# A change to a kernel

A Trainium2 kernel in raw Bass. Each change is traced through the code before it is run; then its result is given, and at the end why.

## The inputs

From the reference program:

~~~python
kernel_name = 'mk_macaron_d1_jaxref_r8_9536fc'
_drawn_inputs = setup_inputs
def setup_inputs(seed: int=0):
    np.random.seed(seed)
    _w = jnp.asarray
    def _L0_attn_setup():
        import jax, jax.numpy as jnp
        import numpy as np
        B, T, D, S = (8, 512, 256, 128)
        def _layernorm(x, gamma, beta, eps=1e-05):
            mu = jnp.mean(x, axis=-1, keepdims=True)
            var = jnp.var(x, axis=-1, keepdims=True)
            return (x - mu) * jax.lax.rsqrt(var + eps) * gamma + beta
        key = jax.random.key(seed)
        ks = jax.random.split(key, 9)
        sd = 0.02
        return {'x': jax.random.normal(ks[0], (B, T, D), dtype=jnp.float32), 'gamma': jnp.ones((D,), dtype=jnp.float32), 'beta': jnp.zeros((D,), dtype=jnp.float32), 'W_in': jax.random.normal(ks[1], (D, 3 * S), dtype=jnp.float32) * sd, 'b_in': jnp.zeros((3 * S,), dtype=jnp.float32), 'W_out': jax.random.normal(ks[2], (S, D), dtype=jnp.float32) * sd, 'b_out': jnp.zeros((D,), dtype=jnp.float32), 'W_skip': jax.random.normal(ks[3], (D, D), dtype=jnp.float32) * sd, 'b_skip': jnp.zeros((D,), dtype=jnp.float32)}
    _L0_attn_in = _L0_attn_setup()
    def _L0_ffn_setup():
        import jax, jax.numpy as jnp
        import numpy as np
        import math
        N_EMBD = 256
        N_HEAD = 16
        HEAD_DIM = N_EMBD // N_HEAD
        B, T = (2, 256)
        key = jax.random.key(seed)
        k1, k2, k3 = jax.random.split(key, 3)
        x = jax.random.normal(k1, (B, T, N_EMBD), dtype=jnp.float32)
        W_gate = jax.random.normal(k2, (N_HEAD, N_EMBD), dtype=jnp.float32) * 0.02
        W_qkv = jax.random.normal(k3, (3 * N_EMBD, N_EMBD), dtype=jnp.float32) * 0.02
        return {'x': x, 'W_gate': W_gate, 'W_qkv': W_qkv}
    _L0_ffn_in = _L0_ffn_setup()
    _d = {'L0_attn_x': _L0_attn_in['x'], 'L0_attn_gamma': _L0_attn_in['gamma'], 'L0_attn_beta': _L0_attn_in['beta'], 'L0_attn_W_in': _L0_attn_in['W_in'], 'L0_attn_b_in': _L0_attn_in['b_in'], 'L0_attn_W_out': _L0_attn_in['W_out'], 'L0_attn_b_out': _L0_attn_in['b_out'], 'L0_attn_W_skip': _L0_attn_in['W_skip'], 'L0_attn_b_skip': _L0_attn_in['b_skip'], 'L0_ffn_W_gate': _L0_ffn_in['W_gate'], 'L0_ffn_W_qkv': _L0_ffn_in['W_qkv']}
    _x0 = _d['L0_attn_x']
    _d['L0_attn_x'] = jax.random.normal(jax.random.fold_in(jax.random.key(seed), 1), (1, 2048, 256), dtype=_x0.dtype)
    del _x0
    return _d
def setup_inputs(seed=0):
    import zlib
    import numpy as np
    out = dict(_drawn_inputs(seed))
    spreads = {'L0_attn_gamma': (1.0, 0.6),
     'L0_attn_beta': (0.0, 0.8),
     'L0_attn_b_in': (0.0, 0.8),
     'L0_attn_b_out': (0.0, 0.1),
     'L0_attn_b_skip': (0.0, 0.1)}
    factors = {'L0_attn_W_in': 3.771,
     'L0_attn_W_out': 3.696,
     'L0_ffn_W_gate': 4.967,
     'L0_ffn_W_qkv': 4.142}
    for name, (base, spread) in spreads.items():
        noise = np.random.default_rng([zlib.crc32(name.encode()), seed]).standard_normal(out[name].shape)
        drawn = base * np.exp(spread * noise) if base else spread * noise
        out[name] = jnp.asarray(drawn.astype(out[name].dtype))
    for name, factor in factors.items():
        out[name] = (out[name] * factor).astype(out[name].dtype)
    return out
~~~

## The kernel

This version passes the check below. Parts that the changes do not touch are left out, as marked.

~~~python
import concourse.bass as bass
from concourse import mybir
from contextlib import ExitStack
T = 2048
D = 256
H = 16
HD = D // H
S = 128
P = 128
EPS = 1e-5
NT = T // P
QW = 512
NCH = T // QW
TC = QW // P
GH = 4
NG = H // GH
NU = NCH * NG
UW = GH * QW
DC = D // P
VW = 32
LAG = 2
RING = 3
TAIL = 3
SCALE = 1.0 / HD ** 0.5
NEG = -1e30
Q_PART = (0, 0, 0, 1, 1, 2)
K_PART = (0, 1, 2, 0, 1, 0)
KQ = HD * len(Q_PART)
KM = KQ + 2
def key_tiles(c):
    return TC * (c + 1)
def slots(c):
    return 2 * key_tiles(c)
def max_banks(c):
    return GH * TC * c + GH // 2 * 5
def before(of, c):
    return NG * sum(of(i) for i in range(c))
KT_ALL, SLOT_ALL, MB_ALL = (before(f, NCH) for f in (key_tiles, slots, max_banks))
def max_pieces(c):
    banks = []
    for hh in range(GH):
        for i in range(TC):
            for cc in range(c):
                banks.append([(hh, i, cc * QW, QW, 0, cc)])
    k0 = c * QW
    for hh in range(0, GH, 2):
        for h in (hh, hh + 1):
            banks.append([(h, 0, k0, P, 0, c), (h, 2, k0, 3 * P, P, c)])
            banks.append([(h, 3, k0, 4 * P, 0, c)])
        banks.append([(hh, 1, k0, 2 * P, 0, c), (hh + 1, 1, k0, 2 * P, 2 * P, c)])
    assert len(banks) == max_banks(c)
    return banks
def spread(steps, fills, tail):
    out, total, done, put = [], sum(s[2] for s in steps), 0, 0
    n = max(0, fills - tail)
    for s in steps:
        out.append(s)
        done += s[2]
        while put < n and put < n * done / total:
            out.append(("max", put, 0))
            put += 1
    while put < fills:
        out.append(("max", put, 0))
        put += 1
    return out
def unit_steps(c, mc, with_row):
    steps = []
    n = key_tiles(c)
# ... lines 69 to 78 left out
def ring(steps):
    return [a if kind == "max" else kind for kind, a, _ in steps if kind in ("max", "row")]
def key_tile(c, j):
    return (TC * c + j, j) if j < TC else (j - TC, 0)
def ahead(l, c, hf):
    if hf == 0:
        return l, c, LAG
    if c < NCH - 1:
        return l, c + 1, 0
    return (l + 1, 0, 0) if l == 0 else None
def pair_steps(l, c, hf, last):
    nxt = ahead(l, c, hf)
    return unit_steps(c, nxt and nxt[1], not last)
def pairs():
    return [(2 * NCH * l + 2 * c + hf, l, c, hf) for l in range(2) for c in range(NCH) for hf in range(2)]
def side_work():
    side = {b: [] for b in range(4 * NCH)}
    side[0] = [("norm", 0, 0), ("turn", 0, 0), ("norm", 0, 1), ("heads", 0, 0), ("turn", 0, 1),
               ("keys", 0, 0), ("heads", 0, 1), ("norm", 0, 2), ("keys", 0, 1)]
    side[1] += [("turn", 0, 2), ("heads", 0, 2), ("norm", 0, 3)]
    side[2] += [("keys", 0, 2)]
    side[3] += [("turn", 0, 3), ("heads", 0, 3)]
    side[4] += [("keys", 0, 3)]
    for c in range(NCH):
        side[2 * c + 3] += [("norms", 0, c)]
        b = side[2 * c + 4]
        if c:
            b += [("turn", 1, c - 1)]
        b += [("turns", 0, c), ("gates", 0, c)]
        if c:
            b += [("heads", 1, c - 1)]
        b += [("branch", 0, c), ("norm", 1, c)]
        if c:
            side[2 * c + 5] = [("keys", 1, c - 1)] + side[2 * c + 5]
    last = NCH - 1
    side[2 * last + 6] += [("turn", 1, last), ("heads", 1, last)]
    side[2 * last + 7] += [("keys", 1, last)]
    return side
SIDE = side_work()
ORDER = [s for b in sorted(SIDE) for s in SIDE[b]]
def norm_number(l, c):
    n = 0
    for kind, ll, cc in ORDER:
        if kind == "norm":
            if (ll, cc) == (l, c):
                return n
            n += 1
        elif kind == "norms":
            n += 2
    raise ValueError(l, c)
def branch_number(c):
    n = 0
    for kind, _, cc in ORDER:
        if kind == "norms":
            if cc == c:
                return n
            n += 2
        n += kind == "norm"
    raise ValueError(c)
def macaron_block(nc, x, gamma, beta, w_in, b_in, w_out, b_out, w_skip, b_skip, w_gate, w_qkv, out):
    f32, bf16 = mybir.dt.float32, mybir.dt.bfloat16
    ALU, ACT, AX = mybir.AluOpType, mybir.ActivationFunctionType, mybir.AxisListType.X
    q_scratch = nc.dram_tensor("q_scratch", (2 * NCH, 3, DC, P, QW), bf16, kind="Internal").ap()
    ctx = ExitStack()
    with ctx:
        def sb(name, shape, dt=f32):
            return ctx.enter_context(nc.sbuf_tensor(name, shape, dt))
        def pb(name, shape, dt=f32):
            return ctx.enter_context(nc.psum_tensor(name, shape, dt))
        def sem(name):
            return ctx.enter_context(nc.semaphore(name))
        x_sb = sb("x_sb", [P, NT, D])
        wqkv_n = sb("wqkv_n", [P, 6, D])
        wg_n = sb("wg_n", [H, D])
# ... lines 153 to 160 left out
        b_out_r = sb("b_out_r", [P, D])
        b_skip_r = sb("b_skip_r", [P, D])
        b_sum = sb("b_sum", [P, D])
        ident = sb("ident", [P, P])
        ident_b = sb("ident_b", [P, P], bf16)
        half = sb("half", [P, TC])
        mask_qk = sb("mask_qk", [P, P], bf16)
        rank = sb("rank", [P, TC, H])
        stats = sb("stats", [P, TC, 6])
        mv = sb("mv", [P, TC, 2])
        var = sb("var", [P, TC])
        rstd = sb("rstd", [P, TC])
        u = sb("u", [P, TC, D])
        u1 = sb("u1", [P, TC, D])
# ... lines 175 to 186 left out
        kv = sb("kv", [P, TC, 2 * HD])
        k_rest = sb("k_rest", [P, TC, HD])
        k_rows = sb("k_rows", [P, TC, P], bf16)
        k_tl = sb("k_tl", [P, 2, T], bf16)
        v_l = sb("v_l", [P, 2, NT, VW])
        q_part = sb("q_part", [P, 3, DC, QW], bf16)
        q_rest = sb("q_rest", [P, DC, QW])
        q_t = sb("q_t", [P, NU * UW], bf16)
        mxp = sb("mxp", [P, GH * TC, NCH])
# ... lines 196 to 212 left out
        ps_x = [pb(f"ps_x{i}", [P, QW]) for i in range(RING)]
# ... lines 214 to 216 left out
        def as_rows(bank):
            return bank[0:2 * GH * TC, 0:P // 2].bitcast(bf16)
        s_xld = [sem(f"s_xld{c}") for c in range(NCH)]
        s_wld = [sem(f"s_wld{i}") for i in range(4)]
# ... lines 221 to 227 left out
        s_ln = sem("s_ln")
# ... lines 229 to 231 left out
        s_gl = sem("s_gl")
        s_gd = sem("s_gd")
        s_ge = sem("s_ge")
        s_kvp = sem("s_kvp")
        s_kvr = sem("s_kvr")
        s_kv = sem("s_kv")
        s_krow = sem("s_krow")
        s_ktp = sem("s_ktp")
        s_kt = sem("s_kt")
        s_qp = sem("s_qp")
        s_q1 = sem("s_q1")
        s_qr = sem("s_qr")
        s_q3 = sem("s_q3")
        s_qw = sem("s_qw")
        s_qt = [sem(f"s_qt{i}") for i in range(len(Q_PART))]
        s_exp = sem("s_exp")
        s_msk = sem("s_msk")
        s_qk = sem("s_qk")
        s_pv = sem("s_pv")
        s_xmm = sem("s_xmm")
        s_xrd = sem("s_xrd")
# ... lines 253 to 261 left out
        s_ya = sem("s_ya")
# ... lines 263 to 277 left out
        def bands(c):
            return x_sb[:, TC * c:TC * c + TC, :]
        @block.sync
        def _(sp):
            for c in range(NCH):
                sp.dma_start(bands(c), x[0, c * QW:(c + 1) * QW, :].rearrange("(t p) d -> p t d", p=P))\
                    .then_inc(s_xld[c], 16)
                if c == 0:
                    sp.dma_start(wqkv_n[:, :, :], w_qkv.rearrange("(r p) d -> p r d", p=P))\
                        .then_inc(s_wld[0], 16)
                    sp.dma_start(wg_n[:, :], w_gate).then_inc(s_wld[0], 16)
            sp.dma_start(w_in_sb[:, :, :], w_in.rearrange("(a p) e -> p a e", p=P)).then_inc(s_wld[1], 16)
            sp.dma_start(w_skip_sb[:, :, :], w_skip.rearrange("(a p) e -> p a e", p=P)).then_inc(s_wld[1], 16)
            sp.dma_start(w_out_sb[:, :], w_out).then_inc(s_wld[1], 16)
            sp.dma_start(gamma_c[:, :], gamma.rearrange("(a p) -> p a", p=P),
                         allow_slow_non_contiguous=True).then_inc(s_wld[2], 16)
            sp.dma_start(beta_c[:, :], beta.rearrange("(a p) -> p a", p=P),
                         allow_slow_non_contiguous=True).then_inc(s_wld[2], 16)
            sp.dma_start(b_in_c[:, :], b_in.rearrange("(a p) -> p a", p=P),
                         allow_slow_non_contiguous=True).then_inc(s_wld[2], 16)
            sp.dma_start(b_out_r[:, :], b_out.partition_broadcast(P)).then_inc(s_wld[3], 16)
            sp.dma_start(b_skip_r[:, :], b_skip.partition_broadcast(P)).then_inc(s_wld[3], 16)
            def heads(l, c):
                n = NCH * l + c
                sp.wait_ge(s_q1, 2 * n + 2)
                sp.wait_ge(s_q3, 2 * n + 2)
                sp.dma_start(q_scratch[n].rearrange("a b p t -> p a b t"), q_part[:, :, :, :])\
                    .then_inc(s_qw, 16)
                sp.wait_ge(s_qw, 16 * (n + 1))
                for r, part in enumerate(Q_PART):
                    for b in range(DC):
                        w = UW * NG // DC
                        o = c * UW * NG + b * w
                        sp.dma_start(
                            q_t[HD * r:HD * r + HD, o:o + w].rearrange("p (h t) -> p h t", t=QW),
                            q_scratch[n, part, b].rearrange("(h d) t -> d h t", d=HD),
                        ).then_inc(s_qt[r], 16)
            def rows_of_maxima(l, v):
                sp.wait_ge(s_mr, v + (NU * l + 1))
                sp.dma_start(q_t[KQ:KM, bass.ds(v * UW, UW)], m_row[:, :]).then_inc(s_md, 16)
            for b, l, c, hf in pairs():
                for kind, ll, cc in SIDE[b]:
# ... lines 320 to 329 left out
                if l == 1 and hf == 1:
                    sp.wait_ge(s_xa, 1 + NU + NG * (c + 1))
                    sp.dma_start(out[0, c * QW:(c + 1) * QW, :].rearrange("(t p) d -> p t d", p=P),
                                 bands(c)).then_inc(s_out, 16)
            sp.wait_ge(s_out, 16 * NCH)
        @block.gpsimd
        def _(pool):
            g = nc.gpsimd
            n_own = [0]
            def own(ins):
                n_own[0] += 1
                ins.then_inc(s_pch, 1)
                pool.wait_ge(s_pch, n_own[0])
            pool.sem_inc(s_xa, 1)
            pool.sem_inc(s_md, 16)
            own(g.memset(ident[:, :], 0.0))
            own(g.affine_select(out=ident[:, :], in_=ident[:, :], compare_op=ALU.not_equal, fill=1.0,
                                base=0, pattern=[[-1, P]], channel_multiplier=1))
            own(g.tensor_copy(ident_b[:, :], ident[:, :]))
            own(g.memset(mask_qk[:, :], 0.0))
            own(g.affine_select(out=mask_qk[:, :], in_=mask_qk[:, :], compare_op=ALU.is_ge, fill=NEG,
                                base=0, pattern=[[-1, P]], channel_multiplier=1))
            own(g.memset(half[:, :], -0.5))
            for h in range(H):
                own(g.memset(rank[:, :, h:h + 1], float(H - h)))
            own(g.memset(k_rows[:, :, :], 0.0))
            own(g.memset(k_rows[:, :, KQ:KM], -1.0))
            own(g.memset(v_l[:, :, :, :], 0.0))
            g.memset(v_l[:, :, :, HD:HD + 1], 2.0).then_inc(s_const, 1)
            pool.wait_ge(s_wld[2], 48)
            own(g.tensor_scalar(b_half[:, :], b_in_c[:, 0:1], 0.5, None, ALU.mult))
            pool.wait_ge(s_wld[3], 32)
            g.tensor_tensor(b_sum[:, :], b_out_r[:, :], b_skip_r[:, :], op=ALU.add).then_inc(s_bsum, 1)
            pool.wait_ge(s_const, 1)
            pool.wait_ge(s_bsum, 1)
            def rstd_of(k):
                pool.wait_ge(s_var, k + 1)
                own(g.tensor_scalar(var[:, :], mv[:, :, 1], EPS, None, ALU.add))
                g.tensor_tensor(rstd[:, :], var[:, :], half[:, :], op=ALU.pow).then_inc(s_std, 1)
            def heads(l, c):
                n = NCH * l + c
                for b in range(DC):
                    pool.wait_ge(s_qr, 2 * n + b + 1)
                    if b == 0 and n:
                        pool.wait_ge(s_qw, 16 * n)
                    own(g.tensor_copy(q_part[:, 1, b, :], q_rest[:, b, :]))
                    g.tensor_tensor(q_part[:, 2, b, :], q_rest[:, b, :], q_part[:, 1, b, :],
                                    op=ALU.subtract).then_inc(s_q3, 1)
                pool.wait_ge(s_kv, n + 1)
                if n:
                    pool.wait_ge(s_ktp, n)
                def part(i):
                    return k_rows[:, :, HD * i:HD * i + HD]
                own(g.tensor_copy(part(0), kv[:, :, 0:HD]))
                own(g.tensor_tensor(k_rest[:, :, :], kv[:, :, 0:HD], part(0), op=ALU.subtract))
                own(g.tensor_copy(part(1), k_rest[:, :, :]))
                own(g.tensor_tensor(part(2), k_rest[:, :, :], part(1), op=ALU.subtract))
                g.tensor_copy(part(3), part(0))
                g.tensor_copy(part(4), part(1))
                g.tensor_copy(part(5), part(0))
                g.tensor_copy(v_l[:, l, TC * c:TC * c + TC, 0:HD], kv[:, :, HD:2 * HD]).then_inc(s_krow, 1)
            def unit(l, c, hf, it):
                un = NU * l + NG * c + 2 * hf + it
                for j in range(TC):
                    for hp in range(2):
                        pool.wait_ge(s_exp, it * slots(c) + (SLOT_ALL * l + before(slots, c) + 2 * hf * slots(c)
                                                             + 2 * j + hp + 3))
                        pr = probs[:, j % 2, 2 * hp:2 * hp + 2, P * j:P * j + P]
                        g.affine_select(out=pr, in_=pr, compare_op=ALU.is_ge, fill=0.0, base=0,
                                        pattern=[[0, 2], [1, P]], channel_multiplier=-1).then_inc(s_msk, 1)
                pool.wait_ge(s_ya, un + 2)
                xs = x_sb[:, TC * c:TC * c + TC, bass.ds(it * GH * HD + 2 * hf * GH * HD, GH * HD)]
                g.tensor_tensor(xs, xs, y_att[:, :, :].rearrange("p (i h) d -> p i (h d)", h=GH),
                                op=ALU.add).then_inc(s_xa, 1)
            def norm(l, c):
                rstd_of(norm_number(l, c))
            def norms(l, c):
                k = branch_number(c)
                rstd_of(k)
                pool.wait_ge(s_ln, k + 1)
                g.tensor_tensor(bands(c), bands(c), b_sum[:, :].unsqueeze(1).to_broadcast([P, TC, D]),
                                op=ALU.add).then_inc(s_xb, 1)
                rstd_of(k + 1)
            def gates(l, c):
                pool.wait_ge(s_al, c + 1)
                if c:
                    pool.wait_ge(s_h, c)
                g.tensor_scalar(keep[:, :], th[:, :], -0.5, 0.5, ALU.mult, ALU.add)
                g.tensor_scalar(alpha[:, :], th[:, :], 0.5, 0.5, ALU.mult, ALU.add).then_inc(s_kp, 1)
                pool.wait_ge(s_h, c + 1)
                pool.wait_ge(s_tc, c + 1)
                if c:
                    pool.wait_ge(s_rp, 2 * c)
                g.tensor_tensor(y_rec[:, :], hst[:, c % 2, :], tc_sb[:, :], op=ALU.mult).then_inc(s_yr, 1)
            work = {"norm": norm, "norms": norms, "heads": heads, "gates": gates}
            for b, l, c, hf in pairs():
                for kind, ll, cc in SIDE[b]:
                    if kind in work:
                        work[kind](ll, cc)
                with pool.Fori(0, 2) as it:
                    unit(l, c, hf, it)
        @block.scalar
        def _(act):
            a = nc.scalar
            act.sem_inc(s_exp, 2)
            act.sem_inc(s_oe, 1)
            for r in range(6):
                act.wait_ge(s_wt, r + 1)
                a.activation(wqkv_t[:, :, r * P:(r + 1) * P],
                             ps_s[r % 2][:, :, 0:P], ACT.Copy).then_inc(s_wte, 1)
            act.wait_ge(s_wt, 7)
            a.activation(wg_t[:, :, :], ps_x[0][:, 0:DC * H].rearrange("p (a h) -> p a h", a=DC), ACT.Copy)\
                .then_inc(s_wte, 1)
            def turn(l, c):
                k = norm_number(l, c)
                n = NCH * l + c
                act.wait_ge(s_tp, k + 1)
                if n:
                    act.wait_ge(s_qp, 2 * n)
                a.activation(ut[:, 0, :], ps_s[0][:, 0, :], ACT.Copy).then_inc(s_ta, 1)
            def heads(l, c):
                n = NCH * l + c
                act.wait_ge(s_gd, n + 1)
                a.activation(ge[:, :, :], gd[:, :, :], ACT.Exp).then_inc(s_ge, 1)
                for b in range(DC):
                    act.wait_ge(s_qp, 2 * n + b + 1)
                    if b == 0 and n:
                        act.wait_ge(s_qw, 16 * n)
                    a.activation(q_part[:, 0, b, :], ps_s[1][:, b, :], ACT.Copy).then_inc(s_q1, 1)
            def keys(l, c):
                act.wait_ge(s_ktp, NCH * l + c + 1)
                a.activation(k_tl[:, l, c * QW:(c + 1) * QW], ps_ob, ACT.Copy).then_inc(s_kt, 1)
            def row(l, v, bank):
                act.wait_ge(s_mt, v + (NU * l + 2))
                act.wait_ge(s_md, 16 * v + (16 * NU * l + 16))
                a.activation(m_row[:, :], as_rows(bank), ACT.Copy).then_inc(s_mr, 1)
            def unit(l, c, hf, it, with_row):
                s0 = SLOT_ALL * l + before(slots, c) + 2 * hf * slots(c)
                k0 = KT_ALL * l + before(key_tiles, c) + 2 * hf * key_tiles(c)
                uses = ring(pair_steps(l, c, hf, not with_row))
                for j in range(key_tiles(c)):
                    i = key_tile(c, j)[1]
                    for hp in range(2):
                        act.wait_ge(s_qk, it * slots(c) + (s0 + 2 * j + hp + 1))
                        if hp == 0:
                            act.wait_ge(s_pv, it * key_tiles(c) + (k0 + j + 1))
                        a.activation(probs[:, j % 2, 2 * hp:2 * hp + 2, P * i:QW],
                                     ps_s[hp][:, :, P * i:QW], ACT.Exp, scale=SCALE).then_inc(s_exp, 1)
                    if j == 2 and with_row:
                        row(l, it + (NG * c + 2 * hf + 1), ps_x[uses.index("row") % RING])
                act.wait_ge(s_pv, it * key_tiles(c) + (k0 + key_tiles(c) + 2))
                a.activation(o_sb[:, :], ps_o[:, :], ACT.Copy).then_inc(s_oe, 1)
            def turns(l, c):
                k = branch_number(c)
                act.wait_ge(s_tp, k + 1)
                if c:
                    act.wait_ge(s_rp, 2 * c)
                a.activation(g_xt[:, 0, :], ps_s[0][:, 0, :], ACT.Copy).then_inc(s_ta, 1)
                act.wait_ge(s_tp, k + 2)
                if c == 0:
                    act.wait_ge(s_wld[2], 48)
                else:
                    act.wait_ge(s_gp, 3 * c)
                a.activation(u2t[:, 0, :], ps_s[1][:, 0, :], ACT.Identity, scale=gamma_c[:, 0:1],
                             bias=beta_c[:, 0:1]).then_inc(s_ta, 1)
            def gates(l, c):
                act.wait_ge(s_gp, 3 * c + 1)
                if c:
                    act.wait_ge(s_kp, c)
                else:
                    act.wait_ge(s_bsum, 1)
                a.activation(th[:, :], ps_x[0][:, :], ACT.Tanh, bias=b_half[:, 0:1], scale=0.5)\
                    .then_inc(s_al, 1)
                act.wait_ge(s_gp, 3 * c + 3)
                if c:
                    act.wait_ge(s_yr, c)
                a.activation(tc_sb[:, :], ps_m[:, :], ACT.Tanh, bias=b_in_c[:, 2:3]).then_inc(s_tc, 1)
            work = {"turn": turn, "heads": heads, "keys": keys, "turns": turns, "gates": gates}
# ... lines 508 to 520 left out
        def _(dve):
# ... lines 522 to 524 left out
            n_own = [0]
            def own(ins):
                n_own[0] += 1
                ins.then_inc(s_dch, 1)
                dve.wait_ge(s_dch, n_own[0])
            def layer_norm(k, src, dst):
# ... lines 531 to 537 left out
                for t in range(TC):
                    last = v_.tensor_scalar(dst[:, t, :], src[:, t, :], mv[:, t, 0:1], rstd[:, t:t + 1],
                                            ALU.subtract, ALU.mult)
                last.then_inc(s_ln, 1)
                dve.wait_ge(s_ln, k + 1)
            def norm(l, c):
                n = NCH * l + c
                if l == 0:
                    dve.wait_ge(s_xld[c], 16)
                else:
                    dve.wait_ge(s_x2, 2 * c + 2)
                if n:
                    dve.wait_ge(s_tp, norm_number(*divmod(n - 1, NCH)) + 1)
                layer_norm(norm_number(l, c), bands(c), u)
            def turn(l, c):
                n = NCH * l + c
                dve.wait_ge(s_tp, norm_number(l, c) + 1)
                if n:
                    dve.wait_ge(s_qp, 2 * n)
                v_.tensor_copy(ut[:, 1, :], ps_s[0][:, 1, :]).then_inc(s_tb, 1)
            def heads(l, c):
                n = NCH * l + c
                dve.wait_ge(s_gl, n + 1)
                gl = ps_m[:, 0:TC * H].rearrange("p (t h) -> p t h", t=TC)
                own(v_.tensor_reduce(gmx[:, :], gl, axis=AX, op=ALU.max))
                v_.tensor_tensor(gd[:, :, :], gl, gmx[:, :].unsqueeze(2).to_broadcast([P, TC, H]),
                                 op=ALU.subtract).then_inc(s_gd, 1)
                dve.wait_ge(s_gd, n + 1)
                own(v_.scalar_tensor_tensor(cand[:, :, :], gd[:, :, :], 0.0, rank[:, :, :],
                                            ALU.is_equal, ALU.mult))
                own(v_.tensor_reduce(cmx[:, :], cand[:, :, :], axis=AX, op=ALU.max))
                own(v_.tensor_tensor(pick[:, :, 0, :], cand[:, :, :],
                                     cmx[:, :].unsqueeze(2).to_broadcast([P, TC, H]), op=ALU.is_equal))
                dve.wait_ge(s_ge, n + 1)
                own(v_.tensor_reduce(gs[:, :], ge[:, :, :], axis=AX, op=ALU.add))
                own(v_.reciprocal(top[:, :], gs[:, :]))
                own(v_.tensor_tensor(pick[:, :, 1, :], pick[:, :, 0, :],
                                     top[:, :].unsqueeze(2).to_broadcast([P, TC, H]), op=ALU.mult))
                if n:
                    dve.wait_ge(s_krow, n)
                for t in range(TC):
                    m = TC * n + t
                    dve.wait_ge(s_kvp, m + 1)
                    w = pick[:, t, :, :].rearrange("p a h -> p (a h)")
                    v_.tensor_tensor(prod[:, :].rearrange("p (g d) -> p g d", d=HD),
                                     ps_x[t % 2][:, :].rearrange("p (g d) -> p g d", d=HD),
                                     w.unsqueeze(2).to_broadcast([P, 2 * H, HD]), op=ALU.mult)\
                        .then_inc(s_kvr, 1)
                    dve.wait_ge(s_kvr, m + 1)
                    last = v_.tensor_reduce(kv[:, t, :].rearrange("p (a d) -> p a d", a=2),
                                            prod[:, :].rearrange("p (a h d) -> p a d h", a=2, h=H),
                                            axis=AX, op=ALU.add)
                    if t < TC - 1:
                        own(last)
                    else:
                        last.then_inc(s_kv, 1)
                        dve.wait_ge(s_kv, n + 1)
                    if t % 2 == 0:
                        b = t // 2
                        dve.wait_ge(s_q1, 2 * n + b + 1)
                        if n:
                            dve.wait_ge(s_q3, 2 * n)
                        v_.tensor_tensor(q_rest[:, b, :], ps_s[1][:, b, :], q_part[:, 0, b, :],
                                         op=ALU.subtract).then_inc(s_qr, 1)
            def maxima(l, mc, mg0, it, uses):
                b0 = MB_ALL * l + before(max_banks, mc) + mg0 * max_banks(mc)
                for r, n in enumerate(uses):
                    if n == "row":
                        continue
                    dve.wait_ge(s_xmm, it * max_banks(mc) + (b0 + n + 1))
                    for hh, i, _, w, col, piece in max_pieces(mc)[n]:
                        last = v_.tensor_reduce(mxp[:, hh * TC + i, piece:piece + 1],
                                                ps_x[r % RING][:, col:col + w], axis=AX, op=ALU.max)
                    last.then_inc(s_xrd, 1)
            def join(l, mc, mg0, it):
                nv = NU * l + NG * mc + mg0
                b0 = MB_ALL * l + before(max_banks, mc) + mg0 * max_banks(mc)
                dve.wait_ge(s_xrd, it * max_banks(mc) + (b0 + max_banks(mc) + 2))
                v_.tensor_reduce(mxf[:, :], mxp[:, :, 0:mc + 1], axis=AX, op=ALU.max).then_inc(s_c1, 1)
                dve.wait_ge(s_c1, it + (nv + 1))
                dve.wait_ge(s_mt, it + (nv + 1))
                v_.tensor_copy(mx2[:, 0:GH * TC], mxf[:, :]).then_inc(s_c2, 1)
                dve.wait_ge(s_c2, it + (nv + 1))
                v_.tensor_tensor(mx2[:, GH * TC:], mxf[:, :], mx2[:, 0:GH * TC], op=ALU.subtract)\
                    .then_inc(s_mx, 1)
                dve.wait_ge(s_mx, it + (nv + 1))
            def unit(l, c, hf, it, last):
                un = NU * l + NG * c + 2 * hf
                nxt = ahead(l, c, hf)
                if nxt:
                    maxima(*nxt, it, ring(pair_steps(l, c, hf, last)))
                    join(*nxt, it)
                dve.wait_ge(s_ot, it + (un + 1))
                o = ps_o[:, :].rearrange("p (g e) -> p g e", e=VW)
                v_.reciprocal(rec[:, :], o[:, :, HD]).then_inc(s_rc, 1)
                dve.wait_ge(s_rc, it + (un + 1))
                dve.wait_ge(s_xa, it + (un + 1))
                v_.tensor_tensor(y_att[:, :, :], o[:, :, 0:HD],
                                 rec[:, :].unsqueeze(2).to_broadcast([P, GH * TC, HD]), op=ALU.mult)\
                    .then_inc(s_ya, 1)
                dve.wait_ge(s_ya, it + (un + 2))
            def norms(l, c):
                k = branch_number(c)
                dve.wait_ge(s_xa, 1 + NG * (c + 1))
                if c:
                    dve.wait_ge(s_tp, branch_number(c - 1) + 2)
                layer_norm(k, bands(c), u1)
                layer_norm(k + 1, u1, u2)
            def turns(l, c):
                k = branch_number(c)
                dve.wait_ge(s_tp, k + 1)
                if c:
                    dve.wait_ge(s_rp, 2 * c)
                v_.tensor_copy(g_xt[:, 1, :], ps_s[0][:, 1, :]).then_inc(s_tb, 1)
                dve.wait_ge(s_tp, k + 2)
                if c == 0:
                    dve.wait_ge(s_wld[2], 48)
                else:
                    dve.wait_ge(s_gp, 3 * c)
                v_.tensor_scalar(u2t[:, 1, :], ps_s[1][:, 1, :], gamma_c[:, 1:2], beta_c[:, 1:2],
                                 ALU.mult, ALU.add).then_inc(s_tb, 1)
            def gates(l, c):
                dve.wait_ge(s_kp, c + 1)
                dve.wait_ge(s_gp, 3 * c + 2)
                v_.scalar_tensor_tensor(inp[:, :], ps_x[1][:, :], b_in_c[:, 1:2], alpha[:, :],
                                        ALU.add, ALU.mult).then_inc(s_in, 1)
                dve.wait_ge(s_in, c + 1)
                h0 = hst[:, (c - 1) % 2, QW - 1:QW] if c else 0.0
                if c:
                    dve.wait_ge(s_yr, c)
                v_.tensor_tensor_scan(hst[:, c % 2, :], keep[:, :], inp[:, :], h0, ALU.mult, ALU.add)\
                    .then_inc(s_h, 1)
                dve.wait_ge(s_h, c + 1)
            def branch(l, c):
                dve.wait_ge(s_xb, c + 1)
                for i in range(2):
                    dve.wait_ge(s_rp, 2 * c + i + 1)
                    xs = x_sb[:, TC * c + 2 * i:TC * c + 2 * i + 2, :].rearrange("p t d -> p (t d)")
                    v_.tensor_tensor(xs, ps_s[0][:, i, :], xs, op=ALU.add).then_inc(s_x2, 1)
            work = {"norm": norm, "turn": turn, "heads": heads, "norms": norms, "turns": turns,
                    "gates": gates, "branch": branch}
# ... lines 679 to 693 left out
        def _(pe):
# ... lines 695 to 697 left out
            pe.wait_ge(s_const, 1)
            pe.wait_ge(s_wld[0], 32)
            for r in range(6):
                if r >= 2:
# ... lines 702 to 718 left out
            def turn(l, c):
                transpose_rows(norm_number(l, c), u, ps_s[0])
            def heads(l, c):
                n = NCH * l + c
                k = norm_number(l, c)
                pe.wait_ge(s_ta, k + 1)
                pe.wait_ge(s_tb, k + 1)
                if n:
                    pe.wait_ge(s_gd, n)
                for t in range(TC):
                    for dc in range(DC):
                        last = mm(ps_m[:, t * H:(t + 1) * H], ut[:, dc, t * P:(t + 1) * P], wg_t[:, dc, :],
                                  start=dc == 0, stop=dc == DC - 1)
                last.then_inc(s_gl, 1)
                for t in range(TC):
                    m = TC * n + t
                    if m >= 2:
                        pe.wait_ge(s_kvr, m - 1)
                    for dc in range(DC):
                        last = mm(ps_x[t % 2][:, :], ut[:, dc, t * P:(t + 1) * P], wqkv_t[:, dc, D:3 * D],
                                  start=dc == 0, stop=dc == DC - 1)
                    last.then_inc(s_kvp, 1)
                    if t % 2 == 0:
                        b = t // 2
                        if n:
                            pe.wait_ge(s_qr, 2 * n)
                        for dc in range(DC):
                            last = mm(ps_s[1][:, b, :], wqkv_t[:, dc, b * P:(b + 1) * P], ut[:, dc, :],
                                      start=dc == 0, stop=dc == DC - 1)
                        last.then_inc(s_qp, 1)
            def keys(l, c):
                n = NCH * l + c
                pe.wait_ge(s_krow, n + 1)
                if n:
                    pe.wait_ge(s_kt, n)
                for t in range(TC):
                    last = tr(ps_ob[:, t * P:(t + 1) * P], k_rows[:, t, :], ident_b[:, :])
                last.then_inc(s_ktp, 1)
# ... lines 757 to 767 left out
            def unit(l, c, hf, it, with_row):
                u_loc = NG * c + 2 * hf
                un = NU * l + u_loc
                s0 = SLOT_ALL * l + before(slots, c) + 2 * hf * slots(c)
                nxt = ahead(l, c, hf)
                if nxt:
                    ml, mc, mg0 = nxt
                    per = max_banks(mc)
                    b0 = MB_ALL * ml + before(max_banks, mc) + mg0 * per
                else:
                    per, b0 = 0, MB_ALL * 2
                steps = pair_steps(l, c, hf, not with_row)
                k_t, v_sb = k_tl[:, l, :], v_l[:, l, :, :]
                uses = ring(steps)
                pe.wait_ge(s_md, it * 16 + 16 * (un + 2))
                r = 0
                for kind, arg, _ in steps:
                    if kind == "qk":
                        j, hp = arg
                        kt, i = key_tile(c, j)
                        pe.wait_ge(s_exp, it * slots(c) + (s0 + 2 * j + hp + 1))
                        for hh in range(2):
                            q0 = it * UW + (u_loc * UW + (2 * hp + hh) * QW + P * i)
                            last = mm(ps_s[hp][:, hh, P * i:QW], k_t[0:KM, kt * P:(kt + 1) * P],
                                      q_t[0:KM, bass.ds(q0, QW - P * i)], start=True, stop=True)
                        last.then_inc(s_qk, 1)
                    elif kind == "pv":
                        j = arg
                        kt, i = key_tile(c, j)
                        if j < TC:
                            pe.wait_ge(s_msk, it * 2 * TC + (2 * TC * un + 2 * j + 2))
                        else:
                            pe.wait_ge(s_exp, it * slots(c) + (s0 + 2 * j + 4))
                        if j == 0:
                            pe.wait_ge(s_ya, it + (un + 1))
                        for hh in range(GH):
                            last = mm(ps_o[VW * hh:VW * hh + VW, P * i:QW], v_sb[:, kt, :],
                                      probs[:, j % 2, hh, P * i:QW], start=j == 0, stop=j == key_tiles(c) - 1)
                        last.then_inc(s_pv, 1)
                    else:
                        if r < RING:
                            pe.wait_ge(s_xrd, it * per + (b0 + 2))
                        elif uses[r - RING] == "row":
                            pe.wait_ge(s_mr, it + (un + 2))
                        else:
                            pe.wait_ge(s_xrd, it * per + (b0 + uses[r - RING] + 3))
                        if kind == "row":
                            pe.wait_ge(s_mx, it + (un + 2))
                            tr(as_rows(ps_x[r % RING]), mx2[:, :], ident_b[:, :]).then_inc(s_mt, 1)
                        else:
                            max_bank(ml, mc, mg0, it, arg, ps_x[r % RING])
                        r += 1
                pe.wait_ge(s_oe, it + (un + 2))
                if with_row:
                    pe.wait_ge(s_mr, it + (un + 2))
                for i in range(TC):
                    last = tr(ps_o[:, i * P:(i + 1) * P], o_sb[:, i * P:(i + 1) * P], ident[:, :])
                last.then_inc(s_ot, 1)
            def turns(l, c):
                k = branch_number(c)
                transpose_rows(k, u1, ps_s[0])
                transpose_rows(k + 1, u2, ps_s[1])
            def gates(l, c):
                k = branch_number(c)
                pe.wait_ge(s_ta, k + 2)
                pe.wait_ge(s_tb, k + 2)
                if c == 0:
                    pe.wait_ge(s_wld[1], 48)
                for b, bank in enumerate((ps_x[0], ps_x[1], ps_m)):
                    for dc in range(DC):
                        last = mm(bank[:, :], w_in_sb[:, dc, b * S:(b + 1) * S], u2t[:, dc, :],
                                  start=dc == 0, stop=dc == DC - 1)
                    last.then_inc(s_gp, 1)
            def gates_read(c):
                pe.wait_ge(s_al, c + 1)
                pe.wait_ge(s_in, c + 1)
                pe.wait_ge(s_tc, c + 1)
            def branch(l, c):
                pe.wait_ge(s_yr, c + 1)
                for t in range(TC):
# ... lines 848 to 853 left out
            def leave(kind, l, c):
# ... lines 855 to 859 left out
                elif kind == "heads":
                    pe.wait_ge(s_gd, n + 1)
                    pe.wait_ge(s_kvr, TC * (n + 1))
                    pe.wait_ge(s_qr, 2 * (n + 1))
                elif kind == "keys":
                    pe.wait_ge(s_kt, n + 1)
# ... lines 866 to 870 left out
                    "branch": branch}
            for b, l, c, hf in pairs():
                if any(kind in work for kind, _, _ in SIDE[b]) and b:
                    un = NU * l + NG * c + 2 * hf
                    s0 = SLOT_ALL * l + before(slots, c) + 2 * hf * slots(c)
                    pe.wait_ge(s_exp, s0 + 2)
                    pe.wait_ge(s_ya, un + 1)
                    nxt = ahead(l, c, hf)
                    if nxt:
                        ml, mc, mg0 = nxt
                        pe.wait_ge(s_xrd, MB_ALL * ml + before(max_banks, mc) + mg0 * max_banks(mc) + 2)
                done = []
                for kind, ll, cc in SIDE[b]:
# ... lines 884 to 893 left out
                if b == 0:
                    for r in range(len(Q_PART)):
                        pe.wait_ge(s_qt[r], 16 * DC)
                    for g0 in range(LAG):
                        for n in range(max_banks(0)):
                            pe.wait_ge(s_xrd, g0 * max_banks(0) + 2 + max(0, n + 1 - RING))
                            max_bank(0, 0, g0, 0, n, ps_x[n % RING])
                    pe.wait_ge(s_mx, 1)
                    pe.wait_ge(s_xrd, LAG * max_banks(0) + 2)
                    tr(as_rows(ps_x[max_banks(0) % RING]), mx2[:, :], ident_b[:, :]).then_inc(s_mt, 1)
                    pe.wait_ge(s_mr, 1)
                if nxt and nxt[2] == 0:
# ... lines 906 to 915 left out
_INS = ['L0_attn_x', 'L0_attn_gamma', 'L0_attn_beta', 'L0_attn_W_in', 'L0_attn_b_in', 'L0_attn_W_out',
        'L0_attn_b_out', 'L0_attn_W_skip', 'L0_attn_b_skip', 'L0_ffn_W_gate', 'L0_ffn_W_qkv']
_OUTS = [((1, T, D), 'float32')]
def kernel(**inputs):
# ... lines 920 to 925 left out
    for name in _INS:
        a = _np.ascontiguousarray(inputs[name])
        arrays[f"in_{name}_dram"] = a
        args.append(nc.dram_tensor(f"in_{name}_dram", a.shape, _mybir.dt.from_np(a.dtype), kind="ExternalInput").ap())
    for i, (shape, dtype) in enumerate(_OUTS):
        dt = _mybir.dt.from_np(_np.dtype(dtype))
        args.append(nc.dram_tensor(f"out_{i}_dram", shape, dt, kind="ExternalOutput").ap())
# ... lines 933 to 937 left out
~~~

## The check

Each version is built for the chip and then run in the instruction-level simulator with its race detector on. The run must end, and the outputs must be finite and agree with the reference within bounds. A version can fail by a data race, a semaphore race, a deadlock, NaN or inf, wrong values, a read of memory that it has not written, or a refusal by the build. The simulator fills memory that was never written with NaN and refuses most reads of bytes that still belong to an earlier tile.

## Change 1, to the kernel above

~~~diff
--- before.py
+++ after.py
@@ -23,8 +23,8 @@
 TAIL = 3
 SCALE = 1.0 / HD ** 0.5
 NEG = -1e30
-Q_PART = (0, 0, 0, 1, 1, 2)
-K_PART = (0, 1, 2, 0, 1, 0)
+Q_PART = (0, 0, 1, 1, 2, 0)
+K_PART = (0, 1, 0, 1, 0, 2)
 KQ = HD * len(Q_PART)
 KM = KQ + 2
 def key_tiles(c):
@@ -32,7 +32,7 @@
 def slots(c):
     return 2 * key_tiles(c)
 def max_banks(c):
-    return GH * TC * c + GH // 2 * 5
+    return GH * TC * c + 1 + 2 * GH + GH // 2
 def before(of, c):
     return NG * sum(of(i) for i in range(c))
 KT_ALL, SLOT_ALL, MB_ALL = (before(f, NCH) for f in (key_tiles, slots, max_banks))
@@ -43,11 +43,12 @@
             for cc in range(c):
                 banks.append([(hh, i, cc * QW, QW, 0, cc)])
     k0 = c * QW
-    for hh in range(0, GH, 2):
-        for h in (hh, hh + 1):
-            banks.append([(h, 0, k0, P, 0, c), (h, 2, k0, 3 * P, P, c)])
-            banks.append([(h, 3, k0, 4 * P, 0, c)])
-        banks.append([(hh, 1, k0, 2 * P, 0, c), (hh + 1, 1, k0, 2 * P, 2 * P, c)])
+    banks.append([(hh, 0, k0, P, P * hh, c) for hh in range(GH)])
+    for hh in range(GH):
+        banks.append([(hh, 2, k0, 3 * P, 0, c)])
+        banks.append([(hh, 3, k0, 4 * P, 0, c)])
+        if hh % 2:
+            banks.append([(h, 1, k0, 2 * P, 2 * P * (h % 2), c) for h in (hh - 1, hh)])
     assert len(banks) == max_banks(c)
     return banks
 def spread(steps, fills, tail):
@@ -98,18 +99,21 @@
     side[1] += [("turn", 0, 2), ("heads", 0, 2), ("norm", 0, 3)]
     side[2] += [("keys", 0, 2)]
     side[3] += [("turn", 0, 3), ("heads", 0, 3)]
+    side[3] += [("norms", 0, 0)]
     side[4] += [("keys", 0, 3)]
     for c in range(NCH):
-        side[2 * c + 3] += [("norms", 0, c)]
-        b = side[2 * c + 4]
+        at = side[2 * c + 4]
+        at += [("turns", 0, c)]
         if c:
-            b += [("turn", 1, c - 1)]
-        b += [("turns", 0, c), ("gates", 0, c)]
+            at += [("turn", 1, c - 1)]
+        at += [("gates", 0, c)]
+        if c < NCH - 1:
+            at += [("norms", 0, c + 1)]
         if c:
-            b += [("heads", 1, c - 1)]
-        b += [("branch", 0, c), ("norm", 1, c)]
+            at += [("heads", 1, c - 1)]
+        at += [("branch", 0, c), ("norm", 1, c)]
         if c:
-            side[2 * c + 5] = [("keys", 1, c - 1)] + side[2 * c + 5]
+            side[2 * c + 5] += [("keys", 1, c - 1)]
     last = NCH - 1
     side[2 * last + 6] += [("turn", 1, last), ("heads", 1, last)]
     side[2 * last + 7] += [("keys", 1, last)]
@@ -165,6 +169,7 @@
         ident_b = sb("ident_b", [P, P], bf16)
         half = sb("half", [P, TC])
         mask_qk = sb("mask_qk", [P, P], bf16)
+        cap = sb("cap", [P, 2 * P])
         rank = sb("rank", [P, TC, H])
         stats = sb("stats", [P, TC, 6])
         mv = sb("mv", [P, TC, 2])
@@ -235,12 +240,16 @@
         s_kvp = sem("s_kvp")
         s_kvr = sem("s_kvr")
         s_kv = sem("s_kv")
+        s_k1 = sem("s_k1")
+        s_kr = sem("s_kr")
+        s_k2 = sem("s_k2")
         s_krow = sem("s_krow")
         s_ktp = sem("s_ktp")
         s_kt = sem("s_kt")
         s_qp = sem("s_qp")
         s_q1 = sem("s_q1")
         s_qr = sem("s_qr")
+        s_q2 = sem("s_q2")
         s_q3 = sem("s_q3")
         s_qw = sem("s_qw")
         s_qt = [sem(f"s_qt{i}") for i in range(len(Q_PART))]
@@ -282,10 +291,6 @@
             for c in range(NCH):
                 sp.dma_start(bands(c), x[0, c * QW:(c + 1) * QW, :].rearrange("(t p) d -> p t d", p=P))\
                     .then_inc(s_xld[c], 16)
-                if c == 0:
-                    sp.dma_start(wqkv_n[:, :, :], w_qkv.rearrange("(r p) d -> p r d", p=P))\
-                        .then_inc(s_wld[0], 16)
-                    sp.dma_start(wg_n[:, :], w_gate).then_inc(s_wld[0], 16)
             sp.dma_start(w_in_sb[:, :, :], w_in.rearrange("(a p) e -> p a e", p=P)).then_inc(s_wld[1], 16)
             sp.dma_start(w_skip_sb[:, :, :], w_skip.rearrange("(a p) e -> p a e", p=P)).then_inc(s_wld[1], 16)
             sp.dma_start(w_out_sb[:, :], w_out).then_inc(s_wld[1], 16)
@@ -299,7 +304,6 @@
             sp.dma_start(b_skip_r[:, :], b_skip.partition_broadcast(P)).then_inc(s_wld[3], 16)
             def heads(l, c):
                 n = NCH * l + c
-                sp.wait_ge(s_q1, 2 * n + 2)
                 sp.wait_ge(s_q3, 2 * n + 2)
                 sp.dma_start(q_scratch[n].rearrange("a b p t -> p a b t"), q_part[:, :, :, :])\
                     .then_inc(s_qw, 16)
@@ -349,6 +353,10 @@
             own(g.memset(mask_qk[:, :], 0.0))
             own(g.affine_select(out=mask_qk[:, :], in_=mask_qk[:, :], compare_op=ALU.is_ge, fill=NEG,
                                 base=0, pattern=[[-1, P]], channel_multiplier=1))
+            own(g.memset(cap[:, :], -NEG))
+            own(g.affine_select(out=cap[:, :].rearrange("p (h q) -> p h q", h=2),
+                                in_=cap[:, :].rearrange("p (h q) -> p h q", h=2), compare_op=ALU.is_ge,
+                                fill=0.0, base=0, pattern=[[0, 2], [1, P]], channel_multiplier=-1))
             own(g.memset(half[:, :], -0.5))
             for h in range(H):
                 own(g.memset(rank[:, :, h:h + 1], float(H - h)))
@@ -369,25 +377,16 @@
             def heads(l, c):
                 n = NCH * l + c
                 for b in range(DC):
-                    pool.wait_ge(s_qr, 2 * n + b + 1)
-                    if b == 0 and n:
-                        pool.wait_ge(s_qw, 16 * n)
-                    own(g.tensor_copy(q_part[:, 1, b, :], q_rest[:, b, :]))
+                    pool.wait_ge(s_q2, 2 * n + b + 1)
                     g.tensor_tensor(q_part[:, 2, b, :], q_rest[:, b, :], q_part[:, 1, b, :],
                                     op=ALU.subtract).then_inc(s_q3, 1)
-                pool.wait_ge(s_kv, n + 1)
-                if n:
-                    pool.wait_ge(s_ktp, n)
-                def part(i):
-                    return k_rows[:, :, HD * i:HD * i + HD]
-                own(g.tensor_copy(part(0), kv[:, :, 0:HD]))
-                own(g.tensor_tensor(k_rest[:, :, :], kv[:, :, 0:HD], part(0), op=ALU.subtract))
-                own(g.tensor_copy(part(1), k_rest[:, :, :]))
-                own(g.tensor_tensor(part(2), k_rest[:, :, :], part(1), op=ALU.subtract))
-                g.tensor_copy(part(3), part(0))
-                g.tensor_copy(part(4), part(1))
-                g.tensor_copy(part(5), part(0))
-                g.tensor_copy(v_l[:, l, TC * c:TC * c + TC, 0:HD], kv[:, :, HD:2 * HD]).then_inc(s_krow, 1)
+                pool.wait_ge(s_k1, n + 1)
+                g.tensor_tensor(k_rest[:, :, :], kv[:, :, 0:HD], k_rows[:, :, 0:HD], op=ALU.subtract)\
+                    .then_inc(s_kr, 1)
+                pool.wait_ge(s_kr, n + 1)
+                pool.wait_ge(s_k2, n + 1)
+                g.tensor_tensor(k_rows[:, :, KQ - HD:KQ], k_rest[:, :, :], k_rows[:, :, HD:2 * HD],
+                                op=ALU.subtract).then_inc(s_krow, 1)
             def unit(l, c, hf, it):
                 un = NU * l + NG * c + 2 * hf + it
                 for j in range(TC):
@@ -395,8 +394,8 @@
                         pool.wait_ge(s_exp, it * slots(c) + (SLOT_ALL * l + before(slots, c) + 2 * hf * slots(c)
                                                              + 2 * j + hp + 3))
                         pr = probs[:, j % 2, 2 * hp:2 * hp + 2, P * j:P * j + P]
-                        g.affine_select(out=pr, in_=pr, compare_op=ALU.is_ge, fill=0.0, base=0,
-                                        pattern=[[0, 2], [1, P]], channel_multiplier=-1).then_inc(s_msk, 1)
+                        g.tensor_tensor(pr, pr, cap[:, :].rearrange("p (h q) -> p h q", h=2), op=ALU.min)\
+                            .then_inc(s_msk, 1)
                 pool.wait_ge(s_ya, un + 2)
                 xs = x_sb[:, TC * c:TC * c + TC, bass.ds(it * GH * HD + 2 * hf * GH * HD, GH * HD)]
                 g.tensor_tensor(xs, xs, y_att[:, :, :].rearrange("p (i h) d -> p i (h d)", h=GH),
@@ -406,10 +405,11 @@
             def norms(l, c):
                 k = branch_number(c)
                 rstd_of(k)
-                pool.wait_ge(s_ln, k + 1)
+                rstd_of(k + 1)
+            def turns(l, c):
+                pool.wait_ge(s_ln, branch_number(c) + 1)
                 g.tensor_tensor(bands(c), bands(c), b_sum[:, :].unsqueeze(1).to_broadcast([P, TC, D]),
                                 op=ALU.add).then_inc(s_xb, 1)
-                rstd_of(k + 1)
             def gates(l, c):
                 pool.wait_ge(s_al, c + 1)
                 if c:
@@ -421,7 +421,7 @@
                 if c:
                     pool.wait_ge(s_rp, 2 * c)
                 g.tensor_tensor(y_rec[:, :], hst[:, c % 2, :], tc_sb[:, :], op=ALU.mult).then_inc(s_yr, 1)
-            work = {"norm": norm, "norms": norms, "heads": heads, "gates": gates}
+            work = {"norm": norm, "norms": norms, "turns": turns, "heads": heads, "gates": gates}
             for b, l, c, hf in pairs():
                 for kind, ll, cc in SIDE[b]:
                     if kind in work:
@@ -433,6 +433,8 @@
             a = nc.scalar
             act.sem_inc(s_exp, 2)
             act.sem_inc(s_oe, 1)
+            act.dma_start(wqkv_n[:, :, :], w_qkv.rearrange("(r p) d -> p r d", p=P)).then_inc(s_wld[0], 16)
+            act.dma_start(wg_n[:, :], w_gate).then_inc(s_wld[0], 16)
             for r in range(6):
                 act.wait_ge(s_wt, r + 1)
                 a.activation(wqkv_t[:, :, r * P:(r + 1) * P],
@@ -456,6 +458,18 @@
                     if b == 0 and n:
                         act.wait_ge(s_qw, 16 * n)
                     a.activation(q_part[:, 0, b, :], ps_s[1][:, b, :], ACT.Copy).then_inc(s_q1, 1)
+                    act.wait_ge(s_qr, 2 * n + b + 1)
+                    a.activation(q_part[:, 1, b, :], q_rest[:, b, :], ACT.Copy).then_inc(s_q2, 1)
+                act.wait_ge(s_kv, n + 1)
+                if n:
+                    act.wait_ge(s_ktp, n)
+                a.activation(v_l[:, l, TC * c:TC * c + TC, 0:HD], kv[:, :, HD:2 * HD], ACT.Copy)
+                rows = k_rows[:, :, 0:KQ].rearrange("p t (g a d) -> p t g a d", g=3, a=2)
+                a.activation(rows[:, :, :, 0, :], kv[:, :, 0:HD].unsqueeze(2).to_broadcast([P, TC, 3, HD]),
+                             ACT.Copy).then_inc(s_k1, 1)
+                act.wait_ge(s_kr, n + 1)
+                a.activation(rows[:, :, 0:2, 1, :], k_rest[:, :, :].unsqueeze(2).to_broadcast([P, TC, 2, HD]),
+                             ACT.Copy).then_inc(s_k2, 1)
             def keys(l, c):
                 act.wait_ge(s_ktp, NCH * l + c + 1)
                 a.activation(k_tl[:, l, c * QW:(c + 1) * QW], ps_ob, ACT.Copy).then_inc(s_kt, 1)
@@ -599,16 +613,18 @@
                             dve.wait_ge(s_q3, 2 * n)
                         v_.tensor_tensor(q_rest[:, b, :], ps_s[1][:, b, :], q_part[:, 0, b, :],
                                          op=ALU.subtract).then_inc(s_qr, 1)
+            mxp_h = mxp[:, :, :].rearrange("p (h i) c -> p h i c", h=GH)
             def maxima(l, mc, mg0, it, uses):
                 b0 = MB_ALL * l + before(max_banks, mc) + mg0 * max_banks(mc)
                 for r, n in enumerate(uses):
                     if n == "row":
                         continue
                     dve.wait_ge(s_xmm, it * max_banks(mc) + (b0 + n + 1))
-                    for hh, i, _, w, col, piece in max_pieces(mc)[n]:
-                        last = v_.tensor_reduce(mxp[:, hh * TC + i, piece:piece + 1],
-                                                ps_x[r % RING][:, col:col + w], axis=AX, op=ALU.max)
-                    last.then_inc(s_xrd, 1)
+                    hh, i, _, w, _, piece = max_pieces(mc)[n][0]
+                    heads = len(max_pieces(mc)[n])
+                    v_.tensor_reduce(mxp_h[:, hh:hh + heads, i, piece],
+                                     ps_x[r % RING][:, 0:heads * w].rearrange("p (h k) -> p h k", k=w),
+                                     axis=AX, op=ALU.max).then_inc(s_xrd, 1)
             def join(l, mc, mg0, it):
                 nv = NU * l + NG * mc + mg0
                 b0 = MB_ALL * l + before(max_banks, mc) + mg0 * max_banks(mc)
@@ -874,7 +890,8 @@
                     un = NU * l + NG * c + 2 * hf
                     s0 = SLOT_ALL * l + before(slots, c) + 2 * hf * slots(c)
                     pe.wait_ge(s_exp, s0 + 2)
-                    pe.wait_ge(s_ya, un + 1)
+                    if any(kind == "keys" for kind, _, _ in SIDE[b]):
+                        pe.wait_ge(s_ya, un + 1)
                     nxt = ahead(l, c, hf)
                     if nxt:
                         ml, mc, mg0 = nxt
~~~

### Trace

**1. Diff inventory.**
- `Q_PART`/`K_PART` are reordered.
- `max_banks` has a new formula, and `max_pieces` packs four heads in one bank.
- `side_work` moves `norms`, `turns` and `turn`.
- A new tile `cap` [128, 256] fp32 is added (1 KiB per partition, small).
- Semaphores `s_k1`, `s_kr`, `s_k2`, `s_q2` are added.
- Two weight DMAs, `wqkv_n` and `wg_n`, move to the scalar queue. The sync queue drops its `s_q1` wait.
- Pool `heads` is split with ScalarE. The mask becomes `min` with `cap`. The `b_sum` add moves to a Pool `turns`.
- DVE `maxima` uses one reduce per bank. The PE wait on `s_ya` becomes conditional on `keys`.

**2. Split products.** The old pairs were q0k0, q0k1, q0k2, q1k0, q1k1, q2k0. The new pairs are q0k0, q0k1, q1k0, q1k1, q2k0, q0k2, the same six. `rows` views columns 0:96 as g=3, a=2, d=16. Its a=0 blocks are 0, 2, 4 (k part 0), and a=1 with g 0:2 gives blocks 1, 3 (part 1). Pool writes `KQ - HD:KQ`, block 5, as part 2. This matches `K_PART`. The views have three free dims, and both broadcasts agree in shape: [P,4,3,16] and [P,4,2,16].

**3. Bank counts.** For c=0 the list has 1 + 4·2 + 2 = 11 banks, and the formula gives 0+1+8+2 = 11. For c=3 both give 48+11 = 59. In the first bank w=128 and four heads fill columns 0:512. In the pair bank w=256 and two heads fill 0:512. The others start at column 0. `mxp_h[:, hh:hh+heads, i, piece]` addresses rows hh·4+i, as before, and every (head, i) gets piece c, so `join` reads no unwritten column. With one head the output is [P,1] from [P,1,w].

**4. Ring with 11 fills.** In the first fill, n=3 waits `s_xrd` ≥ 2+1, so bank 0 has been read. For g0=1, n=0 waits ≥ 13, which is 2 plus all 11. The first row bank is 11%3=2, formerly 1. PE computes it symbolically; ScalarE's matching line is left out. In `unit`, `b0` and `per` come from the same function on PE and DVE, and the last pair's `MB_ALL * 2` + 2 equals all increments. `max_bank` is left out, so how it masks four pieces is not shown; the piece tuples keep their format.

**5. Transpose numbering.** Does the order of norms still match the order of PE transposes?
- `ORDER` gives norm(0,0..3)=0..3, norms0=4,5, norms1=6,7, norm(1,0)=8, norms2=9,10, norm(1,1)=11, norms3=12,13, norm(1,2)=14, norm(1,3)=15.
- PE runs turn 0..3, then turns0 at b=4 (`s_tp` 5,6). At b=6 it runs turns1 (7,8), then turn(1,0) (9). At b=8 it runs turns2 (10,11), turn(1,1) (12). At b=10 it runs turns3 (13,14), turn(1,2) (15). At b=12 it runs turn(1,3) (16).
- Each count is k+1. `s_ta` and `s_tb` follow the same order.

The waits inside `transpose_rows` are left out.

**6. Earlier norms.** norms(0,c+1) sits in side[2c+4] and needs `s_xa` ≥ 1+4(c+2). Chunk c+1 ends in pair 2c+3, and Pool has passed that pair. Its overwrite of `u1`/`u2` waits `s_tp` ≥ `branch_number(c)+2`, which turns(0,c), earlier in the same side, supplies. First trip: norms(0,0) in side[3] needs 5 increments, complete after pair 1. Last: norms(0,3) in side[8] needs 17, complete after pair 7. Pool's `b_sum` add waits `s_ln` ≥ k+1, so the layer norm has read the band; `branch` waits `s_xb`. `rstd_of` is called in k order on Pool, and DVE uses the same side order.

**7. q path.** ScalarE copies part 0 (`s_q1`), DVE waits it and writes `q_rest` (`s_qr`), ScalarE copies part 1 (`s_q2`), Pool subtracts (`s_q3`). The sync queue waiting only `s_q3` ≥ 2n+2 inherits `s_q1` through this chain. Reuse of `q_part` is held by ScalarE's `s_qw` wait at b=0, which precedes part 1 and hence Pool's part 2. `q_rest` reuse waits `s_q3` ≥ 2n, and ScalarE's read lies before it.

**8. k path.** ScalarE waits `s_kv` and `s_ktp` ≥ n before `k_rows`. Pool waits `s_k1`, subtracts, raises `s_kr`; ScalarE writes part 1, raises `s_k2`; Pool finishes and raises `s_krow`. The next `kv` write waits `s_krow` ≥ n, covering both readers, and `k_rest` is covered through the following `s_kv`. The `v_l` copy carries no increment. Its neighbour on the same queue raises `s_k1`, and the Trainium skill (PSUM page) gives ScalarE's queue as strict FIFO, so `s_krow` reaches PE behind it. The initial memsets precede `s_const`, which PE waits before `s_wt` lets ScalarE begin.

**9. Deadlock in the new ScalarE waits.** heads(0,1) waits `s_ktp` ≥ 1; keys(0,0) precedes it in side[0]. heads(1,0) at side[6] needs keys(0,3), in side[4]. heads(1,1) at side[8] needs keys(1,0), in side[7], before it. keys(1,c-1) placed in side[2c+5] still precedes that pair's look-ahead. Pool reaches `heads` after `gates` and `norms`, and DVE serves those in that order. No cycle appears.

**10. Mask.** `cap` keeps 1e30 where q−p ≥ 0 and 0 elsewhere. The exponentials are nonnegative, so `min` preserves or zeroes them, and an overflowed infinity under the mask also becomes 0. `cap` is written under `own` before `s_const`. All operands are in SBUF, legal for Pool.

**11. Weight DMAs.** Both are on the scalar queue, and the total of 32 on `s_wld[0]` is what PE awaits. No partial value is used.

**12. The relaxed `s_ya` wait.** Which side work writes the bank of `ps_o`? `ps_x` takes three banks, `ps_s` four and `ps_o` one, which fills eight. `ps_m` must therefore share one, and its declaration is left out. `heads` and `gates` use `ps_x[0]`, `ps_x[1]` and `ps_m` together, which fits `ps_m` being the third ring bank, guarded by the retained `s_xrd` wait. `ps_ob` would be the view of `ps_o`, and sides with `keys` keep the wait. `ps_s` is guarded by `s_exp` ≥ s0+2. The printed lines show no conflict, but the alias is not proved.

**13. Weighing.** No printed line yields a fault. The riskiest access is PE writing `ps_m` while DVE may still read `ps_o`; if `ps_m` is a ring bank, it is not the bank of `ps_o`, and the retained `pe.wait_ge(s_xrd, ...)` guards it against DVE's reads of the ring. Next is `k_rows`, shared by ScalarE and Pool and closed by `s_k1`, `s_kr`, `s_k2`. The forecast is a pass, with residual risk in the left-out alias and `max_bank`.

Verdict before the run: it passes the check (chance of passing: 82 in 100).

### Result

The version was refused by the build.

~~~text
AssertionError: tensor_tensor on nc.gpsimd: min with in0 dt.float32, in1 dt.float32 and out dt.float32 has no Pool-engine datapath: with a floating-point out the Pool engine runs only pow, or add, subtract and mult on floating-point inputs (neuron-cc: NCC_IBIR766 "the Pool engine only supports pow/add/subtract/mult for float TensorTensor", or NCC_IXCG966 / NCC_IXCG083 when in0 is a 32- or 64-bit integer); use nc.vector.tensor_tensor
  line 950, in kernel: macaron_block(nc, *args)
  line 339, in macaron_block: @block.gpsimd
  line 430, in _: unit(l, c, hf, it)
  line 397, in unit: g.tensor_tensor(pr, pr, cap[:, :].rearrange("p (h q) -> p h q", h=2), op=ALU.min)\
~~~

## Trying a fix

The message refuses `tensor_tensor` with `min` on `nc.gpsimd` where both inputs and the output are float32: with a floating-point output that engine runs only `pow`, or add, subtract and mult. The call is the mask in Pool's `unit`, with `op=ALU.min` on `pr` and `cap`, and the change put it there in place of `affine_select`. Step 10 checked the values and the memory, not whether the engine has the operation. A repair has to zero the entries where q-p is negative, also where the exponential overflowed. Multiplying by a 0/1 tile is a legal operation, but infinity times 0 is NaN. Moving `min` to VectorE would move `s_msk` into another queue order. `affine_select` selects by position and keeps queue, shape and counts. `cap` then has no reader, so its allocation and two writes go. Every other printed `g.tensor_tensor` uses add, subtract, mult or `pow`.

~~~diff
--- before.py
+++ after.py
@@ -170,5 +170,4 @@
         half = sb("half", [P, TC])
         mask_qk = sb("mask_qk", [P, P], bf16)
-        cap = sb("cap", [P, 2 * P])
         rank = sb("rank", [P, TC, H])
         stats = sb("stats", [P, TC, 6])
@@ -354,8 +353,4 @@
             own(g.affine_select(out=mask_qk[:, :], in_=mask_qk[:, :], compare_op=ALU.is_ge, fill=NEG,
                                 base=0, pattern=[[-1, P]], channel_multiplier=1))
-            own(g.memset(cap[:, :], -NEG))
-            own(g.affine_select(out=cap[:, :].rearrange("p (h q) -> p h q", h=2),
-                                in_=cap[:, :].rearrange("p (h q) -> p h q", h=2), compare_op=ALU.is_ge,
-                                fill=0.0, base=0, pattern=[[0, 2], [1, P]], channel_multiplier=-1))
             own(g.memset(half[:, :], -0.5))
             for h in range(H):
@@ -395,6 +390,6 @@
                                                              + 2 * j + hp + 3))
                         pr = probs[:, j % 2, 2 * hp:2 * hp + 2, P * j:P * j + P]
-                        g.tensor_tensor(pr, pr, cap[:, :].rearrange("p (h q) -> p h q", h=2), op=ALU.min)\
-                            .then_inc(s_msk, 1)
+                        g.affine_select(out=pr, in_=pr, compare_op=ALU.is_ge, fill=0.0, base=0,
+                                        pattern=[[0, 2], [1, P]], channel_multiplier=-1).then_inc(s_msk, 1)
                 pool.wait_ge(s_ya, un + 2)
                 xs = x_sb[:, TC * c:TC * c + TC, bass.ds(it * GH * HD + 2 * hf * GH * HD, GH * HD)]
~~~

The mask is again the call that passed in the kernel before the change, with one `s_msk` increment per piece. `own` counts its own calls, so removing the two writes of `cap` shifts no awaited number. The refusal stopped the build inside the Pool block, so the new ScalarE copies, the DVE reduces and the PE order are untried. The left-out alias of `ps_m` and the left-out `max_bank` are the main risks; the traced counts favour a pass. Chance of passing: 83 in 100.

The patched version passed the check.

The run confirms that the refusal came from the `min` call and that the rest of the change builds and passes with `affine_select` back in its place; the patched version was not run on a chip. The patch cures the fault for the check. It gives up only the mask by `min` with `cap`. Whether `cap` could have stayed was not tested alone. The forecast's risks in the left-out alias and `max_bank` raised no failure.

## Why change 1 failed

The rule that decides the case is the builder's: a Pool `tensor_tensor` with a floating-point output needs an operation with a datapath there, whatever the memory, the shapes and the semaphores. The message is its source. Before the change these lines were protected because the mask was an `affine_select`, another instruction, to which the list does not apply.

On a chip. The build refuses this version, so no program exists and nothing reaches a chip.

The trace in hindsight. Step 10 went wrong. It proved that `min` with `cap` gives the right numbers, then closed with "All operands are in SBUF, legal for Pool." That tests the memory and leaves the operation untested. The printed code held a clue, though no proof: every printed Pool `tensor_tensor` of the kernel before the change uses add, subtract, mult or pow, and this diff introduces the first `min`.

Step 13 inherited the error by ranking `ps_m` and `k_rows` as the riskiest accesses and never the new operation.

The recounted values of steps 3 to 6 hold: 11 and 59 banks, `s_xrd` 13, `s_xa` 5 and 17. The patched version's pass raised nothing against the moved side work or the relaxed `s_ya` wait.

To carry over. When a change swaps a Pool instruction for `tensor_tensor`, check the ALU operation together with the operand dtypes against what the engine accepts: for floating-point output the message allows only pow, or add, subtract and mult on floating-point inputs. Operands in SBUF and a correct formula do not settle it.
